# A change to a kernel

A Trainium2 kernel in raw Bass. Each change is traced through the code before it is run; then its result is given, and at the end why.

## The inputs

From the reference program:

~~~python
kernel_name = 'mk_cond_resid_d4_seqx_r8_055f47'
~~~

The reference program's inputs, by name, type and shape:

~~~text
x: float32 [8, 128, 512]
itok_B_2_6: int32 [8]
itok_B_1_7: int32 [8]
itok_B_0_23: int32 [8]
itok_Bx16_0_63: int32 [8, 16]
itok_B_207_1644: int32 [8]
L0_cond_W_gate: float32 [1376, 512]
L0_cond_W_up: float32 [1376, 512]
L0_cond_W_down: float32 [512, 1376]
L0_cond_A_gate: float32 [1, 16, 16, 512]
L0_cond_B_gate: float32 [1, 16, 1376, 16]
L0_cond_A_up: float32 [1, 16, 16, 512]
L0_cond_B_up: float32 [1, 16, 1376, 16]
L0_cond_A_down: float32 [1, 16, 16, 1376]
L0_cond_B_down: float32 [1, 16, 512, 16]
L1_cond_weight: float32 [512, 512]
L1_cond_bias: float32 [512]
L1_cond_lora_a_weights: float32 [8, 16, 512]
L1_cond_lora_b_weights: float32 [8, 512, 16]
L1_cond_scaling_factors: float32 [8]
L2_cond_W: float32 [512, 512]
L2_cond_b: float32 [512]
L2_cond_lora_As: float32 [32, 512, 16]
L2_cond_lora_Bs: float32 [32, 16, 512]
L3_cond_Wq: float32 [4096, 512]
L3_cond_Wk: float32 [1024, 512]
L3_cond_Wv: float32 [1024, 512]
L3_cond_Wo: float32 [512, 4096]
L3_cond_q_norm_w: float32 [128]
L3_cond_k_norm_w: float32 [128]
L3_cond_k_cache: float32 [64, 32, 8, 128]
L3_cond_v_cache: float32 [64, 32, 8, 128]
~~~

## The kernel

This version passes the check below. Parts that the changes do not touch are left out, as marked.

~~~python
from contextlib import ExitStack
import numpy as np
import concourse.bass as bass
from concourse import mybir
F32 = mybir.dt.float32
I32 = mybir.dt.int32
ALU = mybir.AluOpType
ACT = mybir.ActivationFunctionType
AX = mybir.AxisListType
P = 128
B, S, H = 8, 128, 512
KT = H // P
R = 16
F = 1376
FT = -(-F // P)
# ... lines 16 to 19 left out
BLK = 4
NBLK = B // BLK
TB = BLK * S
D, HQ, HK = 128, 32, 8
REP = HQ // HK
PAGES, PSIZE, NPP = 64, 32, 16
L = NPP * PSIZE
LT = L // P
NK = L + S
JT = NK // P
G = 2
NPAIR = HK // G
HP = G * REP
NH = HP + G
SCALE0, SCALE2 = 0.5, 2.0
SCALE = 1.0 / float(np.sqrt(D))
# ... lines 36 to 41 stand in the diff
        self.sem, self.base, self.n = sem, base, 0
    def inc(self, ins):
        self.n += 1
        return ins.then_inc(self.sem, 1)
    def value(self, back=0):
        return self.base + (self.n - back)
def build_program(nc, a):
    x, out = a["x"], a["out"]
    x_scratch = nc.dram_tensor("x3_transposed", [B, P, KT * S], F32).ap()
    ctx = ExitStack()
    with ctx:
        def sem(name):
            return ctx.enter_context(nc.semaphore(name))
        def tensor(scope, name, shape, dt=F32):
            return scope.enter_context(nc.sbuf_tensor(name, shape, dt))
        bank = [ctx.enter_context(nc.psum_tensor(f"bank{i}", [P, 512], F32)) for i in range(2)]
        wide = [ctx.enter_context(nc.psum_tensor(f"wide{i}", [P, 1024], F32)) for i in range(2)]
        tail = [ctx.enter_context(nc.psum_tensor(f"tail{i}", [P, 512], F32)) for i in range(2)]
        ident = tensor(ctx, "ident", [P, P])
        lane = tensor(ctx, "lane", [P, 1], I32)
        lane_f = tensor(ctx, "lane_f", [P, 1])
# ... lines 63 to 70 left out
        seqlens = tensor(ctx, "seqlens", [P, B], I32)
# ... lines 72 to 78 left out
        row_d = tensor(ctx, "row_d", [P, B], I32)
        row_o = tensor(ctx, "row_o", [P, B], I32)
        row_i = tensor(ctx, "row_i", [P, B, KT], I32)
# ... lines 82 to 87 stand in the diff
        s_rows = sem("rows_ready")
        s_scale = sem("scale_gathered")
# ... lines 90 to 157 left out
        for raw_t, wait, dst in ((w1_raw, s_w1, w1T), (w2_raw, s_w2, w2T)):
# ... lines 159 to 173 left out
        with nc.Block() as block:
# ... lines 175 to 255 left out
            def _(dve):
                step = Count(s_dve)
                def then(ins):
                    step.inc(ins)
                    dve.wait_ge(s_dve, step.value())
# ... lines 261 to 288 left out
                v.tensor_scalar(mask2[:, :], hot16[:, :], SCALE2, None, ALU.mult).then_inc(s_rows, 1)
# ... lines 290 to 305 left out
        s_xs = sem("xT_stored")
        s_gu = sem("gate_up_full")
        s_si = sem("silu_ready")
        s_act = sem("act_ready")
        s_yf = sem("layer_out_full")
        s_x1 = sem("x_updated")
        s_res = sem("bias_added")
        m_full = [sem(f"xpose_full{i}") for i in range(2)]
        m_free = [sem(f"xpose_free{i}") for i in range(2)]
        NXT = 4
        NA, NB_ = 2 * NXT, 2 * NXT + 5
        NY = 3 * BLK
# ... lines 318 to 321 left out
        with nc.Block() as block:
            @block.sync
            def _(sp):
# ... lines 325 to 346 stand in the diff
                with pe.Fori(0, NBLK) as t:
# ... lines 348 to 354 stand in the diff
                            for i in range(BLK):
                                last = nc.tensor.transpose(bank[k % 2][:, i * S:(i + 1) * S], xb[:, i, k * P:(k + 1) * P], ident[:, :])
                            full[k % 2].inc(last)
                        begin(0)
                        begin(1)
                    def lora_rows(aT, rhs, rows):
                        begin(1)
                        for k, n in enumerate(rows):
# ... lines 363 to 369 stand in the diff
                        y.inc(nc.tensor.matmul(yb[:, :], lora[:, i * S:(i + 1) * S], loraB[:, :], start=False, stop=True))
                    pe.wait_ge(s_x, t * 16 + 16)
                    transpose_x()
                    lora_rows(lambda k, n: agT[:, k, :], xT, [P] * KT)
# ... lines 374 to 398 stand in the diff
                with act.Fori(0, NBLK) as t:
                    full = Count(m_full[0], t * NA)
                    def copy_x():
                        for k in range(0, KT, 2):
# ... lines 403 to 413 stand in the diff
            @block.vector
            def _(dve):
                v = nc.vector
                with dve.Fori(0, NBLK) as t:
                    full = Count(m_full[1], t * NB_)
                    y = Count(s_yf, t * NY)
                    def arrive():
                        full.n += 1
                        dve.wait_ge(m_full[1], full.value())
                    def copy_x():
                        for k in range(1, KT, 2):
                            arrive()
                            v.tensor_copy(xT[:, k, :], bank[1][:, :]).then_inc(m_free[1], 1)
                    def mask_rows(dst, mask):
                        arrive()
                        v.tensor_tensor(dst[:, :].rearrange("p (b c) -> p b c", b=BLK), bank[1][:, :].rearrange("p (b c) -> p b c", b=BLK),
                                        mask[:, bass.ds(t * BLK, BLK)].rearrange("p (b o) -> p b o", o=1).to_broadcast([P, BLK, S]),
                                        ALU.mult).then_inc(m_free[1], 1)
                    def update(i, base):
# ... lines 433 to 439 stand in the diff
                    for j, n in enumerate(FROWS):
                        dve.wait_ge(s_si, t * FT + j + 1)
                        v.tensor_tensor(actT[0:n, j, :], silu[0:n, j % 2, :], up_bank(j)[0:n, :], ALU.mult).then_inc(s_act, 1)
# ... lines 443 to 445 left out
                    for n, mask in enumerate((mask1, mask2)):
                        copy_x()
                        mask_rows(tg, mask)
                        dve.wait_ge(s_res, t * 2 + n + 1)
# ... lines 450 to 457 stand in the diff
    wo_raw = tensor(ctx, "wo_raw", [P, KT, QW])
    wqT = tensor(ctx, "wqT", [P, KT, QW])
    wkvT = tensor(ctx, "wkvT", [P, KT, 2 * G * D])
    woT = tensor(ctx, "woT", [P, HP, H])
    xTb = tensor(ctx, "xTb", [P, KT, S])
    k_raw = tensor(ctx, "k_raw", [P, LT, G * D])
    vt = tensor(ctx, "vt", [P, JT, G * D])
    rows_now = tensor(ctx, "rows_now", [P, LT], I32)
    qk = tensor(ctx, "qk", [P, NH, D])
    ra = tensor(ctx, "ra", [P, NH, D])
    rb = tensor(ctx, "rb", [P, NH, D])
    qT = tensor(ctx, "qT", [P, G, REP * S])
    kT = tensor(ctx, "kT", [P, G, NK])
    sm = tensor(ctx, "sm", [P, 2, NK])
    pr = tensor(ctx, "pr", [P, HP, NK])
    prT = tensor(ctx, "prT", [P, G, JT, REP * S])
    oT = tensor(ctx, "oT", [P, G, REP * S])
    rope = tensor(ctx, "rope", [P, B, 2, 2, D])
    trig = prT[:, 0, 0:4, :].rearrange("p c (b d) -> p c b d", b=B)
    normw = tensor(ctx, "normw", [P, 2, D])
    freq = tensor(ctx, "freq", [P, D // 2])
    pos = tensor(ctx, "pos", [P, B])
    seq_f = tensor(ctx, "seq_f", [P, B])
    key_no = tensor(ctx, "key_no", [P, NK])
    bias = tensor(ctx, "bias", [P, NK])
    ss = tensor(ctx, "ss", [P, NH])
    var = tensor(ctx, "var", [P, NH])
    rs = tensor(ctx, "rs", [P, NH])
    nt = tensor(ctx, "nt", [P, NH])
    mx = tensor(ctx, "mx", [P, HP])
    nm = tensor(ctx, "nm", [P, HP])
    den = tensor(ctx, "den", [P, HP])
    rden = tensor(ctx, "rden", [P, HP])
    tick = tensor(ctx, "tick", [P, 3])
    s_in = sem("norm_weights_loaded")
    s_w = sem("pair_weights_loaded")
    s_xt = sem("xTb_loaded")
    s_k = sem("cached_keys_loaded")
    s_v = sem("cached_values_loaded")
    s_rowsnow = sem("rows_now_ready")
    s_rowskv = sem("pair_rows_ready")
    s_carry = sem("pool_waits_carried")
    s_keyno = sem("key_numbers_made")
    s_trig = sem("angles_ready")
    s_sincos = sem("sines_ready")
    s_step = sem("dve_step3")
    s_kc = sem("new_keys_copied")
    s_sq = sem("squares_ready")
    s_rope = sem("rotated")
    s_sfull = sem("scores_full")
    s_sfree = sem("scores_masked")
    s_nm = sem("negative_max_ready")
    s_exp = sem("exp_done")
    s_rden = sem("denominator_ready")
    s_p = sem("probs_ready")
    s_pv = sem("values_summed")
    s_o = sem("values_copied")
# ... lines 515 to 526 stand in the diff
        for t in range(2 * G):
            yield [wkv_raw[:, t, k * P:(k + 1) * P] for k in range(KT)], wkvT[:, :, t * P:(t + 1) * P]
        for h in range(HP):
            yield [wo_raw[:, t, h * D:(h + 1) * D] for t in range(KT)], woT[:, h, :].rearrange("p (t c) -> p t c", t=KT)
    k_rows = a["L3_cond_k_cache"].rearrange("a s (e g) d -> (a s e) (g d)", g=G)
# ... lines 532 to 550 stand in the diff
            nc.gpsimd.memset(tick[:, 1:3], 0.0).then_inc(s_keyno, 1)
# ... lines 552 to 561 stand in the diff
                nc.gpsimd.dma_start(wkv_raw[:, G:2 * G, :], a["L3_cond_Wv"][bass.ds(pair * (G * D), G * D)].rearrange("(t p) h -> p t h", p=P)).then_inc(s_w, 16)
# ... lines 563 to 581 stand in the diff
                                                     bass.IndirectOffsetOnAxis(ap=rows_now[:, t:t + 1], axis=0)).then_inc(s_v, 16)
# ... lines 583 to 662 stand in the diff
            act.wait_ge(s_trig, 1)
# ... lines 664 to 724 stand in the diff
            step = Count(s_step)
            def then(ins):
                step.inc(ins)
                dve.wait_ge(s_step, step.value())
# ... lines 729 to 735 stand in the diff
            c1 = np.float32(6.28125)
            c2 = np.float32(np.floor((TWO_PI - float(c1)) * 2.0 ** 21) / 2.0 ** 21)
# ... lines 738 to 751 stand in the diff
            for i in range(2):
                w1 = normw[:, i:i + 1, 0:half].to_broadcast([P, B, half])
# ... lines 754 to 757 left out
                last = v.tensor_tensor(rope[:, :, i, 1, half:D], sin, w1, ALU.mult)
            then(last)
# ... lines 760 to 844 stand in the diff
          "L0_cond_W_gate", "L0_cond_W_up", "L0_cond_W_down", "L0_cond_A_gate", "L0_cond_B_gate", "L0_cond_A_up",
# ... lines 846 to 860 left out
~~~

## The check

Each version is built for the chip and then run in the instruction-level simulator with its race detector on. The run must end, and the outputs must be finite and agree with the reference within bounds. A version can fail by a data race, a semaphore race, a deadlock, NaN or inf, wrong values, a read of memory that it has not written, or a refusal by the build. The simulator fills memory that was never written with NaN and refuses most reads of bytes that still belong to an earlier tile.

## Change 1, to the kernel above

~~~diff
--- before.py
+++ after.py
@@ -36,6 +36,7 @@
 THETA, EPS = 10000.0, 1e-6
 NEG = -1e30
 TWO_PI = 2.0 * np.pi
+FIRST = 1
 ROUND = 1.5 * 2.0 ** 23
 class Count:
     def __init__(self, sem, base=0):
@@ -82,6 +83,7 @@
         row_kv = tensor(ctx, "row_kv", [P, B * LT], I32)
         kv_f = tensor(ctx, "kv_f", [P, B * LT])
         scale1 = tensor(ctx, "scale1", [P, 1])
+        prime = tensor(ctx, "prime", [P, 16])
         x_acc = tensor(ctx, "x_acc", [P, B, H])
         s_const = sem("constants_made")
         s_small = sem("small_loaded")
@@ -325,22 +327,25 @@
                 for t in range(NBLK):
                     if t:
                         sp.wait_ge(s_xa, t)
+                        sp.wait_ge(s_xs, t * (16 * BLK))
                     sp.dma_start(xb[:, :, :], x[t * BLK:(t + 1) * BLK].rearrange("b p h -> p b h")).then_inc(s_x, 16)
-                    sp.wait_ge(m_free[0], (t + 1) * NA)
-                    sp.wait_ge(m_free[1], (t + 1) * NB_)
+                    sp.wait_ge(m_free[0], (t + 1) * NA + FIRST)
+                    sp.wait_ge(m_free[1], (t + 1) * NB_ + FIRST)
                     for i in range(BLK):
                         sp.dma_start(x_scratch[t * BLK + i].rearrange("p (k c) -> p k c", k=KT),
                                      xT[:, :, i * S:(i + 1) * S]).then_inc(s_xs, 16)
                 sp.wait_ge(s_xs, 16 * B)
             @block.gpsimd
             def _(pool):
+                for i, primed in enumerate((m_free[0], m_free[1], s_act, s_x1)):
+                    nc.gpsimd.memset(prime[:, i:i + 1], 0.0).then_inc(primed, FIRST)
                 with pool.Fori(0, NBLK) as t:
                     for n, bias in enumerate((bias1, bias2)):
-                        pool.wait_ge(s_x1, t * NY + BLK * (n + 1))
+                        pool.wait_ge(s_x1, t * NY + BLK * (n + 1) + FIRST)
                         for i in range(BLK):
                             last = nc.gpsimd.tensor_tensor(xres[:, i, :], xb[:, i, :], bias[:, :], ALU.add)
                         last.then_inc(s_res, 1)
-                    pool.wait_ge(s_x1, t * NY + NY)
+                    pool.wait_ge(s_x1, t * NY + NY + FIRST)
                     nc.gpsimd.tensor_copy(x_acc[:, bass.ds(t * BLK, BLK), :], xb[:, :, :]).then_inc(s_xa, 1)
             @block.tensor
             def _(pe):
@@ -348,7 +353,7 @@
                     full = [Count(m_full[0], t * NA), Count(m_full[1], t * NB_)]
                     y = Count(s_yf, t * NY)
                     def begin(i):
-                        pe.wait_ge(m_free[i], full[i].value())
+                        pe.wait_ge(m_free[i], full[i].value() + FIRST)
                     def transpose_x():
                         for k in range(KT):
                             begin(k % 2)
@@ -363,7 +368,7 @@
                             last = nc.tensor.matmul(bank[1][:, :], aT(k, n), rhs[0:n, k, :], start=(k == 0), stop=(k == len(rows) - 1))
                         full[1].inc(last)
                     def layer_out(i, lhs, rhs, rows, lora, loraB):
-                        pe.wait_ge(s_x1, y.value(1) if y.n else y.value())
+                        pe.wait_ge(s_x1, (y.value(1) if y.n else y.value()) + FIRST)
                         yb = tail[y.n % 2]
                         for k, n in enumerate(rows):
                             nc.tensor.matmul(yb[:, :], lhs[0:n, k, i * S:(i + 1) * S], rhs[0:n, k, :], start=(k == 0), stop=False)
@@ -374,25 +379,25 @@
                     lora_rows(lambda k, n: auT[:, k, :], xT, [P] * KT)
                     begin(1)
                     for j, n in enumerate(FROWS):
-                        pe.wait_ge(s_act, t * FT + max(j - 1, 0))
+                        pe.wait_ge(s_act, t * FT + max(j - 1, 0) + FIRST)
                         for w, tl, bT, dst in ((wgT, tg, bgT, gate_bank(j)), (wuT, tu, buT, up_bank(j))):
                             for k in range(KT):
                                 nc.tensor.matmul(dst[0:n, :], w[:, k, j * P:j * P + n], xT[:, k, :], start=(k == 0), stop=False)
                             last = nc.tensor.matmul(dst[0:n, :], bT[:, j * P:j * P + n], tl[:, :], start=False, stop=True)
                         last.then_inc(s_gu, 1)
-                    pe.wait_ge(s_act, t * FT + FT)
+                    pe.wait_ge(s_act, t * FT + FT + FIRST)
                     lora_rows(lambda k, n: adT[0:n, k, :], actT, FROWS)
                     begin(1)
                     for i in range(BLK):
                         layer_out(i, actT, wdT, FROWS, td, bdT)
                     for n, (aT, w, bT) in enumerate(((a1T, w1T, b1T), (a2T, w2T, b2T))):
-                        pe.wait_ge(s_x1, y.value())
+                        pe.wait_ge(s_x1, y.value() + FIRST)
                         transpose_x()
                         lora_rows(lambda k, m: aT[:, k].rearrange("p b r -> p (b r)") if aT is a2T else aT[:, k, :], xT, [P] * KT)
                         begin(1)
                         for i in range(BLK):
                             layer_out(i, xT, w, [P] * KT, tg, bT)
-                    pe.wait_ge(s_x1, y.value())
+                    pe.wait_ge(s_x1, y.value() + FIRST)
                     transpose_x()
             @block.scalar
             def _(act):
@@ -403,11 +408,10 @@
                             full.n += 1
                             act.wait_ge(m_full[0], full.value())
                             nc.scalar.copy(xT[:, k, :], bank[0][:, :]).then_inc(m_free[0], 1)
-                    act.wait_ge(s_xs, t * (16 * BLK))
                     copy_x()
                     for j, n in enumerate(FROWS):
                         act.wait_ge(s_gu, t * FT + j + 1)
-                        act.wait_ge(s_act, t * FT + max(j - 1, 0))
+                        act.wait_ge(s_act, t * FT + max(j - 1, 0) + FIRST)
                         nc.scalar.activation(silu[0:n, j % 2, :], gate_bank(j)[0:n, :], ACT.Silu).then_inc(s_si, 1)
                     for _ in range(NXT - 1):
                         copy_x()
@@ -433,7 +437,6 @@
                         y.n += 1
                         dve.wait_ge(s_yf, y.value())
                         v.tensor_tensor(xb[:, i, :], tail[(y.n - 1) % 2][:, :], base[:, i, :], ALU.add).then_inc(s_x1, 1)
-                    dve.wait_ge(s_xs, t * (16 * BLK))
                     copy_x()
                     mask_rows(tg, mask0)
                     mask_rows(tu, mask0)
@@ -450,8 +453,8 @@
                         for i in range(BLK):
                             update(i, xres)
                     copy_x()
-        build_attention(nc, a, ctx, tensor, sem, bank, wide, tail, ident, lane_f, seqlens, row_kv, x_acc, x_scratch, out)
-def build_attention(nc, a, ctx, tensor, sem, bank, wide, tail, ident, lane_f, seqlens, row_kv, x_acc, x_scratch, out):
+        build_attention(nc, a, ctx, tensor, sem, bank, wide, tail, ident, lane_f, seqlens, row_kv, prime, x_acc, x_scratch, out)
+def build_attention(nc, a, ctx, tensor, sem, bank, wide, tail, ident, lane_f, seqlens, row_kv, prime, x_acc, x_scratch, out):
     QW = HP * D
     wq_raw = tensor(ctx, "wq_raw", [P, HP, H])
     wkv_raw = tensor(ctx, "wkv_raw", [P, 2 * G, H])
@@ -515,12 +518,13 @@
     s_y = sem("out_share_full")
     s_yadd = sem("out_share_added")
     s_out = sem("out_stored")
+    t_full = [sem(f"probs_transposed{i}") for i in range(2)]
+    t_free = [sem(f"probs_copied{i}") for i in range(2)]
     c_full = [sem(f"chunk_full{i}") for i in range(2)]
     c_free = [sem(f"chunk_free{i}") for i in range(2)]
-    WCH = HP + 2 * G + HP
-    UCH = 8 + G * JT
-    assert WCH % 2 == 0 and UCH % 2 == 0
-    WC, UC = WCH // 2, UCH // 2
+    WC = (HP + 2 * G + HP) // 2
+    FRONT, BACK = (5, 4), (1, 1)
+    PAIRC = [WC + B * (FRONT[i] + BACK[i]) for i in range(2)]
     def weight_jobs():
         for t in range(HP):
             yield [wq_raw[:, t, k * P:(k + 1) * P] for k in range(KT)], wqT[:, :, t * P:(t + 1) * P]
@@ -532,19 +536,30 @@
     v_rows = a["L3_cond_v_cache"].rearrange("a s (e g) d -> (a s e) (g d)", g=G)
     def unit(pair, b):
         return pair * B + b
-    def chunk_base(pair, b):
-        return pair * (WC + B * UC) + b * UC + WC
+    def uses(i, pair, b):
+        if isinstance(b, int) and b == 0:
+            return pair * PAIRC[i] + WC
+        return pair * PAIRC[i] + (b - 1) * (FRONT[i] + BACK[i]) + (WC + FRONT[i])
+    def turns(eng, pair, turn):
+        turn(pair, 0, True, False)
+        with eng.Fori(0, B - 1) as last:
+            turn(pair, last + 1, True, True)
+        turn(pair, B, False, True)
     with nc.Block() as block:
         @block.sync
         def _(sp):
             sp.dma_start(normw[:, 0, :], a["L3_cond_q_norm_w"].rearrange("(o d) -> o d", o=1).to_broadcast([P, D])).then_inc(s_in, 16)
             sp.dma_start(normw[:, 1, :], a["L3_cond_k_norm_w"].rearrange("(o d) -> o d", o=1).to_broadcast([P, D])).then_inc(s_in, 16)
             sp.dma_start(freq[:, :], a["inv_freq"].rearrange("(o d) -> o d", o=1).to_broadcast([P, D // 2])).then_inc(s_in, 16)
-            sp.wait_ge(s_yadd, NPAIR * B)
+            sp.wait_ge(s_yadd, NPAIR * B + FIRST)
             sp.dma_start(out.rearrange("b p h -> p b h"), x_acc[:, :, :]).then_inc(s_out, 16)
             sp.wait_ge(s_out, 16)
         @block.gpsimd
         def _(pool):
+            for i, primed in enumerate((s_rowskv, s_sq, s_pv, s_carry, c_free[0], c_free[1], t_free[0], t_free[1],
+                                        s_sfree, s_o, s_yadd, s_rope, s_p)):
+                nc.gpsimd.memset(prime[:, i:i + 1], 0.0).then_inc(primed, FIRST)
+            nc.gpsimd.memset(prime[:, 15:16], 0.0).then_inc(s_sfull, HP)
             nc.gpsimd.iota(key_no[:, 0:L], [[1, L]], base=0, channel_multiplier=0,
                            allow_small_or_imprecise_dtypes=True).then_inc(s_keyno, 1)
             nc.gpsimd.memset(key_no[:, L:NK], -1.0).then_inc(s_keyno, 1)
@@ -552,10 +567,10 @@
             pool.wait_ge(s_keyno, 3)
             NCARRY = 1 + 3 * B
             def carry(n):
-                pool.wait_ge(s_carry, n)
+                pool.wait_ge(s_carry, n + FIRST)
                 nc.gpsimd.tensor_tensor(tick[:, 2:3], tick[:, 1:2], tick[:, 1:2], ALU.add).then_inc(s_carry, 1)
             with pool.Fori(0, NPAIR) as pair:
-                pool.wait_ge(s_sq, pair * (B * G))
+                pool.wait_ge(s_sq, pair * (B * G) + FIRST)
                 carry(pair * NCARRY)
                 nc.gpsimd.dma_start(wq_raw[:, :, :], a["L3_cond_Wq"][bass.ds(pair * QW, QW)].rearrange("(t p) h -> p t h", p=P)).then_inc(s_w, 16)
                 nc.gpsimd.dma_start(wkv_raw[:, 0:G, :], a["L3_cond_Wk"][bass.ds(pair * (G * D), G * D)].rearrange("(t p) h -> p t h", p=P)).then_inc(s_w, 16)
@@ -563,19 +578,18 @@
                 nc.gpsimd.dma_start(wo_raw[:, :, :], a["L3_cond_Wo"][:, bass.ds(pair * QW, QW)].rearrange("(t p) e -> p t e", p=P)).then_inc(s_w, 16)
                 with pool.Fori(0, B) as b:
                     u = unit(pair, b)
-                    pool.wait_ge(s_sq, u * G)
+                    pool.wait_ge(s_sfull, u * HP + 1)
                     carry(pair * NCARRY + b * 3 + 1)
                     nc.gpsimd.dma_start(xTb[:, :, :].rearrange("p k c -> p (k c)"),
                                         x_scratch[bass.ds(b, 1)].rearrange("o p n -> (o p) n")).then_inc(s_xt, 16)
-                    pool.wait_ge(s_rowskv, pair)
+                    pool.wait_ge(s_rowskv, pair + FIRST)
                     nc.gpsimd.tensor_copy(rows_now[:, :], row_kv[:, bass.ds(b * LT, LT)]).then_inc(s_rowsnow, 1)
-                    pool.wait_ge(s_sfull, u * HP)
                     pool.wait_ge(s_rowsnow, u + 1)
                     carry(pair * NCARRY + b * 3 + 2)
                     for t in range(LT):
                         nc.gpsimd.indirect_dma_start(k_raw[:, t, :], None, k_rows,
                                                      bass.IndirectOffsetOnAxis(ap=rows_now[:, t:t + 1], axis=0)).then_inc(s_k, 16)
-                    pool.wait_ge(s_pv, u * G)
+                    pool.wait_ge(s_pv, u * G + FIRST)
                     carry(pair * NCARRY + b * 3 + 3)
                     for t in range(LT):
                         nc.gpsimd.indirect_dma_start(vt[:, t, :], None, v_rows,
@@ -583,80 +597,106 @@
                     pool.wait_ge(s_v, (u + 1) * (16 * LT))
         @block.tensor
         def _(pe):
+            def turn(pair, b, front, back):
+                n, u = unit(pair, b), unit(pair, b - 1)
+                full = [Count(c, uses(i, pair, b)) for i, c in enumerate(c_full)]
+                def begin(i):
+                    pe.wait_ge(c_free[i], full[i].value() + FIRST)
+                def project(i, w, width):
+                    begin(i)
+                    for k in range(KT):
+                        last = nc.tensor.matmul(bank[i][:, 0:width], xTb[:, k, :], w[:, k, :], start=(k == 0), stop=(k == KT - 1))
+                    full[i].inc(last)
+                def transposes(i, pieces):
+                    begin(i)
+                    for c, piece in enumerate(pieces):
+                        last = nc.tensor.transpose(bank[i][:, c * P:(c + 1) * P], piece, ident[:, :])
+                    full[i].inc(last)
+                def probs_of(g, j):
+                    return [pr[:, g * REP + i, j * P:(j + 1) * P] for i in range(REP)]
+                def probs_wide(g, w):
+                    pe.wait_ge(s_p, u * HP + (g + 1) * REP + FIRST)
+                    pe.wait_ge(t_free[w], u * G + g + FIRST)
+                    for c, piece in enumerate(probs_of(g, 2 * w) + probs_of(g, 2 * w + 1)):
+                        last = nc.tensor.transpose(wide[w][:, c * P:(c + 1) * P], piece, ident[:, :])
+                    last.then_inc(t_full[w], 1)
+                def values(g, w):
+                    pe.wait_ge(t_free[w], u * G + g + 1 + FIRST)
+                    for j in (2 * w, 2 * w + 1):
+                        nc.tensor.matmul(tail[g][:, :], vt[:, j, g * D:(g + 1) * D], prT[:, g, j, :], start=(j == 0), stop=False)
+                def values_new(g, i):
+                    begin(i)
+                    j = JT - 1
+                    nc.tensor.matmul(tail[g][:, :], vt[:, j, g * D:(g + 1) * D], prT[:, g, j, :], start=False, stop=True).then_inc(s_pv, 1)
+                def score(h):
+                    if h < 2:
+                        pe.wait_ge(t_free[h], n * G + FIRST)
+                        pe.wait_ge(s_sfree, n * HP + FIRST)
+                    else:
+                        pe.wait_ge(s_sfree, n * HP + (h - 1) + FIRST)
+                    g, i = h // REP, h % REP
+                    q = qT[:, g, i * S:(i + 1) * S]
+                    nc.tensor.matmul(wide[h % 2][:, 0:L], q, kT[:, g, 0:L], start=True, stop=True)
+                    nc.tensor.matmul(wide[h % 2][:, L:NK], q, kT[:, g, L:NK], start=True, stop=True).then_inc(s_sfull, 1)
+                if front:
+                    begin(0)
+                    begin(1)
+                    pe.wait_ge(s_xt, n * 16 + 16)
+                    project(0, wkvT[:, :, 0:G * D], G * D)
+                    project(1, wqT[:, :, 0:REP * D], REP * D)
+                if back:
+                    pe.wait_ge(s_sfree, u * HP + HP + FIRST)
+                    probs_wide(0, 0)
+                    probs_wide(0, 1)
+                    transposes(1, probs_of(0, JT - 1))
+                if front:
+                    project(0, wqT[:, :, REP * D:QW], REP * D)
+                if back:
+                    pe.wait_ge(s_yadd, u + FIRST)
+                    pe.wait_ge(s_v, u * (16 * LT) + 16 * LT)
+                    values(0, 0)
+                    probs_wide(1, 0)
+                    values(0, 1)
+                    probs_wide(1, 1)
+                    values_new(0, 1)
+                    transposes(0, probs_of(1, JT - 1))
+                if front:
+                    pe.wait_ge(s_k, n * (16 * LT) + 16 * LT)
+                    transposes(1, [k_raw[:, t, 0:D] for t in range(LT)])
+                if back:
+                    pe.wait_ge(s_o, u * G + FIRST)
+                    values(1, 0)
+                    values(1, 1)
+                    values_new(1, 0)
+                if front:
+                    transposes(0, [k_raw[:, t, D:2 * D] for t in range(LT)])
+                    project(0, wkvT[:, :, G * D:2 * G * D], G * D)
+                if back:
+                    for h in range(HP):
+                        if h % REP == 0:
+                            pe.wait_ge(s_o, u * G + h // REP + 1 + FIRST)
+                        last = nc.tensor.matmul(tail[0][:, :], oT[:, h // REP, (h % REP) * S:(h % REP + 1) * S], woT[:, h, :],
+                                                start=(h == 0), stop=(h == HP - 1))
+                    last.then_inc(s_y, 1)
+                if front:
+                    pe.wait_ge(s_rope, n * G + 1 + FIRST)
+                    transposes(1, [ra[:, i, :] for i in range(REP)])
+                    transposes(0, [ra[:, REP + i, :] for i in range(G)])
+                    pe.wait_ge(s_rope, n * G + 2 + FIRST)
+                    transposes(1, [ra[:, REP + G + i, :] for i in range(REP)])
+                    begin(0)
+                    begin(1)
+                    for h in range(HP):
+                        score(h)
             with pe.Fori(0, NPAIR) as pair:
-                full = [Count(c, pair * (WC + B * UC)) for c in c_full]
+                full = [Count(c, pair * PAIRC[i]) for i, c in enumerate(c_full)]
                 pe.wait_ge(s_w, pair * 64 + 64)
                 for i, (pieces, _) in enumerate(weight_jobs()):
-                    pe.wait_ge(c_free[i % 2], full[i % 2].value())
+                    pe.wait_ge(c_free[i % 2], full[i % 2].value() + FIRST)
                     for c, piece in enumerate(pieces):
                         last = nc.tensor.transpose(bank[i % 2][:, c * P:(c + 1) * P], piece, ident[:, :])
                     full[i % 2].inc(last)
-                with pe.Fori(0, B) as b:
-                    u = unit(pair, b)
-                    full = [Count(c, chunk_base(pair, b)) for c in c_full]
-                    def begin(i):
-                        pe.wait_ge(c_free[i], full[i].value())
-                    def project(i, w):
-                        begin(i)
-                        for k in range(KT):
-                            last = nc.tensor.matmul(bank[i][:, :], xTb[:, k, :], w[:, k, :], start=(k == 0), stop=(k == KT - 1))
-                        full[i].inc(last)
-                        return last
-                    def transposes(i, pieces):
-                        begin(i)
-                        for c, piece in enumerate(pieces):
-                            last = nc.tensor.transpose(bank[i][:, c * P:(c + 1) * P], piece, ident[:, :])
-                        full[i].inc(last)
-                        return last
-                    def score(h):
-                        if h < 2:
-                            pe.wait_ge(s_sfree, u * HP)
-                        else:
-                            pe.wait_ge(s_sfree, u * HP + (h - 1))
-                        g, i = h // REP, h % REP
-                        q = qT[:, g, i * S:(i + 1) * S]
-                        nc.tensor.matmul(wide[h % 2][:, 0:L], q, kT[:, g, 0:L], start=True, stop=True)
-                        nc.tensor.matmul(wide[h % 2][:, L:NK], q, kT[:, g, L:NK], start=True, stop=True).then_inc(s_sfull, 1)
-                    begin(0)
-                    begin(1)
-                    pe.wait_ge(s_xt, u * 16 + 16)
-                    project(0, wkvT)
-                    project(1, wqT[:, :, 0:REP * D])
-                    project(0, wqT[:, :, REP * D:QW])
-                    pe.wait_ge(s_k, (u + 1) * (16 * LT))
-                    transposes(1, [k_raw[:, t, 0:D] for t in range(LT)])
-                    transposes(0, [k_raw[:, t, D:2 * D] for t in range(LT)])
-                    pe.wait_ge(s_rope, u * G + 1)
-                    transposes(1, [ra[:, i, :] for i in range(REP)])
-                    transposes(0, [ra[:, REP + i, :] for i in range(G)])
-                    begin(0)
-                    begin(1)
-                    for h in range(REP):
-                        score(h)
-                    pe.wait_ge(s_rope, u * G + 2)
-                    transposes(1, [ra[:, REP + G + i, :] for i in range(REP)])
-                    begin(1)
-                    for h in range(REP, HP):
-                        score(h)
-                    for g in range(G):
-                        pe.wait_ge(s_p, u * HP + (g + 1) * REP)
-                        for j in range(JT):
-                            transposes((g * JT + j) % 2, [pr[:, g * REP + i, j * P:(j + 1) * P] for i in range(REP)])
-                        begin(0)
-                        begin(1)
-                        pe.wait_ge(s_o, u * G + g)
-                        if g == 0:
-                            pe.wait_ge(s_v, (u + 1) * (16 * LT))
-                        for j in range(JT):
-                            last = nc.tensor.matmul(tail[0][:, :], vt[:, j, g * D:(g + 1) * D], prT[:, g, j, :], start=(j == 0), stop=(j == JT - 1))
-                        last.then_inc(s_pv, 1)
-                    pe.wait_ge(s_yadd, u)
-                    for h in range(HP):
-                        if h % REP == 0:
-                            pe.wait_ge(s_o, u * G + h // REP + 1)
-                        last = nc.tensor.matmul(tail[1][:, :], oT[:, h // REP, (h % REP) * S:(h % REP + 1) * S], woT[:, h, :],
-                                                start=(h == 0), stop=(h == HP - 1))
-                    last.then_inc(s_y, 1)
+                turns(pe, pair, turn)
         @block.scalar
         def _(act):
             ac = nc.scalar
@@ -664,61 +704,71 @@
             for i in range(2):
                 last = ac.activation(trig[:, 2 + i, :, :], trig[:, i, :, :], ACT.Sin)
             last.then_inc(s_sincos, 1)
+            def turn(pair, b, front, back):
+                n, u = unit(pair, b), unit(pair, b - 1)
+                full0 = Count(c_full[0], uses(0, pair, b))
+                def arrive():
+                    full0.n += 1
+                    act.wait_ge(c_full[0], full0.value())
+                def squares(h0, m):
+                    for h in range(h0, h0 + m):
+                        last = ac.activation(ra[:, h, :], qk[:, h, :], ACT.Square, accum_out=ss[:, h:h + 1])
+                    last.then_inc(s_sq, 1)
+                def copy_probs(g):
+                    act.wait_ge(t_full[0], u * G + g + 1)
+                    ac.copy(prT[:, g, 0:2, :], wide[0][:, :].rearrange("p (j c) -> p j c", j=2)).then_inc(t_free[0], 1)
+                def copy_values(g):
+                    act.wait_ge(s_pv, u * G + g + 1 + FIRST)
+                    ac.copy(oT[:, g, :], tail[g][:, :]).then_inc(s_o, 1)
+                def exponential(h):
+                    act.wait_ge(s_nm, n * HP + h + 1)
+                    if h % REP == 0:
+                        act.wait_ge(s_pv, n * G + FIRST)
+                    ac.activation(pr[:, h, :], sm[:, h % 2, :], ACT.Exp, bias=nm[:, h:h + 1], scale=SCALE,
+                                  accum_out=den[:, h:h + 1]).then_inc(s_exp, 1)
+                def normalise(h):
+                    act.wait_ge(s_rden, n * HP + h + 1)
+                    ac.activation(pr[:, h, :], pr[:, h, :], ACT.Copy, scale=rden[:, h:h + 1]).then_inc(s_p, 1)
+                if front:
+                    arrive()
+                    act.wait_ge(s_rope, n * G + FIRST)
+                    ac.copy(qk[:, REP:REP + G, :], bank[0][:, 0:G * D].rearrange("p (h d) -> p h d", d=D)).then_inc(c_free[0], 1)
+                if back:
+                    copy_probs(0)
+                if front:
+                    act.wait_ge(c_free[0], full0.value() + FIRST)
+                    act.wait_ge(c_free[1], uses(1, pair, b) + 1 + FIRST)
+                    squares(0, REP + G)
+                    arrive()
+                    ac.copy(qk[:, REP + G:NH, :], bank[0][:, :].rearrange("p (h d) -> p h d", d=D)).then_inc(c_free[0], 1)
+                    act.wait_ge(c_free[0], full0.value() + FIRST)
+                    squares(REP + G, REP)
+                if back:
+                    copy_probs(1)
+                    copy_values(0)
+                    arrive()
+                    ac.copy(prT[:, 1, JT - 1, :], bank[0][:, :]).then_inc(c_free[0], 1)
+                    copy_values(1)
+                if front:
+                    arrive()
+                    ac.copy(kT[:, 1, 0:L], bank[0][:, :]).then_inc(c_free[0], 1)
+                    arrive()
+                    ac.copy(vt[:, LT, :], bank[0][:, 0:G * D]).then_inc(c_free[0], 1)
+                    arrive()
+                    ac.copy(kT[:, :, L:NK], bank[0][:, 0:G * S].rearrange("p (g c) -> p g c", g=G)).then_inc(c_free[0], 1)
+                    for h in range(HP):
+                        exponential(h)
+                        if h:
+                            normalise(h - 1)
+                    normalise(HP - 1)
             with act.Fori(0, NPAIR) as pair:
-                full = Count(c_full[0], pair * (WC + B * UC))
+                full = Count(c_full[0], pair * PAIRC[0])
                 for i, (_, dst) in enumerate(weight_jobs()):
                     if i % 2 == 0:
                         full.n += 1
                         act.wait_ge(c_full[0], full.value())
                         ac.copy(dst, bank[0][:, :].rearrange("p (t c) -> p t c", t=KT)).then_inc(c_free[0], 1)
-                with act.Fori(0, B) as b:
-                    u = unit(pair, b)
-                    full0 = Count(c_full[0], chunk_base(pair, b))
-                    def arrive():
-                        full0.n += 1
-                        act.wait_ge(c_full[0], full0.value())
-                    def squares(h0, n):
-                        for h in range(h0, h0 + n):
-                            last = ac.activation(ra[:, h, :], qk[:, h, :], ACT.Square, accum_out=ss[:, h:h + 1])
-                        last.then_inc(s_sq, 1)
-                    arrive()
-                    act.wait_ge(s_rope, u * G)
-                    ac.copy(qk[:, REP:REP + G, :], bank[0][:, 0:G * D].rearrange("p (h d) -> p h d", d=D)).then_inc(s_kc, 1)
-                    ac.copy(vt[:, LT, :], bank[0][:, G * D:2 * G * D]).then_inc(c_free[0], 1)
-                    act.wait_ge(s_kc, u + 1)
-                    act.wait_ge(c_free[1], chunk_base(pair, b) + 1)
-                    squares(0, REP + G)
-                    arrive()
-                    ac.copy(qk[:, REP + G:NH, :], bank[0][:, :].rearrange("p (h d) -> p h d", d=D)).then_inc(c_free[0], 1)
-                    act.wait_ge(c_free[0], full0.value())
-                    squares(REP + G, REP)
-                    arrive()
-                    ac.copy(kT[:, 1, 0:L], bank[0][:, :]).then_inc(c_free[0], 1)
-                    arrive()
-                    ac.copy(kT[:, :, L:NK], bank[0][:, 0:G * S].rearrange("p (g c) -> p g c", g=G)).then_inc(c_free[0], 1)
-                    def exponential(h):
-                        act.wait_ge(s_nm, u * HP + h + 1)
-                        if h % REP == 0:
-                            act.wait_ge(s_pv, u * G)
-                        ac.activation(pr[:, h, :], sm[:, h % 2, :], ACT.Exp, bias=nm[:, h:h + 1], scale=SCALE,
-                                      accum_out=den[:, h:h + 1]).then_inc(s_exp, 1)
-                    def normalise(h):
-                        act.wait_ge(s_rden, u * HP + h + 1)
-                        ac.activation(pr[:, h, :], pr[:, h, :], ACT.Copy, scale=rden[:, h:h + 1]).then_inc(s_p, 1)
-                    def copy_probs(g):
-                        for j in range(JT):
-                            if (g * JT + j) % 2 == 0:
-                                arrive()
-                                ac.copy(prT[:, g, j, :], bank[0][:, :]).then_inc(c_free[0], 1)
-                        act.wait_ge(s_pv, u * G + g + 1)
-                        ac.copy(oT[:, g, :], tail[0][:, :]).then_inc(s_o, 1)
-                    for h in range(HP):
-                        exponential(h)
-                        if h:
-                            normalise(h - 1)
-                    normalise(HP - 1)
-                    for g in range(G):
-                        copy_probs(g)
+                turns(act, pair, turn)
         @block.vector
         def _(dve):
             v = nc.vector
@@ -729,7 +779,7 @@
             dve.wait_ge(s_in, 48)
             v.tensor_copy(seq_f[:, :], seqlens[:, :])
             then(v.tensor_scalar(pos[:, :], seqlens[:, :], lane_f[:, 0:1], None, ALU.add))
-            angle, turns = trig[:, 2, :, :], trig[:, 3, :, :]
+            angle, turned = trig[:, 2, :, :], trig[:, 3, :, :]
             for b in range(B):
                 last = v.tensor_scalar(angle[:, b, :], freq[:, :], pos[:, b:b + 1], None, ALU.mult)
             then(last)
@@ -738,14 +788,14 @@
             c3 = np.float32(TWO_PI - float(c1) - float(c2))
             for i, quarter in ((0, 0.0), (1, 0.25)):
                 red = trig[:, i, :, :]
-                then(v.tensor_scalar(turns, angle, 1.0 / TWO_PI, quarter, ALU.mult, ALU.add))
-                then(v.tensor_scalar(turns, turns, ROUND, ROUND, ALU.add, ALU.subtract))
-                then(v.scalar_tensor_tensor(red, turns, -float(c1), angle, ALU.mult, ALU.add))
-                then(v.scalar_tensor_tensor(red, turns, -float(c2), red, ALU.mult, ALU.add))
-                then(v.scalar_tensor_tensor(red, turns, -float(c3), red, ALU.mult, ALU.add))
+                then(v.tensor_scalar(turned, angle, 1.0 / TWO_PI, quarter, ALU.mult, ALU.add))
+                then(v.tensor_scalar(turned, turned, ROUND, ROUND, ALU.add, ALU.subtract))
+                then(v.scalar_tensor_tensor(red, turned, -float(c1), angle, ALU.mult, ALU.add))
+                then(v.scalar_tensor_tensor(red, turned, -float(c2), red, ALU.mult, ALU.add))
+                then(v.scalar_tensor_tensor(red, turned, -float(c3), red, ALU.mult, ALU.add))
                 then(v.tensor_scalar(red, red, quarter * TWO_PI, 3.1415925, ALU.add, ALU.min))
                 then(v.tensor_scalar(red, red, -3.1415925, None, ALU.max))
-            v.tensor_scalar(turns[:, 0, 0:1], pos[:, 0:1], 0.0, None, ALU.mult).then_inc(s_trig, 1)
+            v.tensor_scalar(turned[:, 0, 0:1], pos[:, 0:1], 0.0, None, ALU.mult).then_inc(s_trig, 1)
             dve.wait_ge(s_sincos, 1)
             half = D // 2
             sin, cos = trig[:, 2, :, :], trig[:, 3, :, :]
@@ -760,85 +810,89 @@
             dve.wait_ge(s_keyno, 2)
             first_steps = step.n
             NSTEP = 33
+            def turn(pair, b, front, back):
+                n, u = unit(pair, b), unit(pair, b - 1)
+                full1 = Count(c_full[1], uses(1, pair, b))
+                at = Count(s_step, n * NSTEP + first_steps)
+                def then(ins):
+                    at.inc(ins)
+                    dve.wait_ge(s_step, at.value())
+                def arrive():
+                    full1.n += 1
+                    dve.wait_ge(c_full[1], full1.value())
+                def rotate(part, h0, m0, kinds):
+                    dve.wait_ge(s_sq, n * G + part + 1 + FIRST)
+                    x_, y_, t_ = var[:, h0:h0 + m0], rs[:, h0:h0 + m0], nt[:, h0:h0 + m0]
+                    then(v.tensor_scalar(x_, ss[:, h0:h0 + m0], 1.0 / D, EPS, ALU.mult, ALU.add))
+                    then(v.tensor_scalar(y_.bitcast(I32), x_.bitcast(I32), -0.5, float(0x5F3759DF), ALU.mult, ALU.add))
+                    for _ in range(4):
+                        then(v.tensor_tensor(t_, y_, y_, ALU.mult))
+                        then(v.scalar_tensor_tensor(t_, t_, -0.5, x_, ALU.mult, ALU.mult))
+                        then(v.scalar_tensor_tensor(y_, t_, 1.5, y_, ALU.add, ALU.mult))
+                    for k0, m, kind in kinds:
+                        q, o, s = qk[:, k0:k0 + m, :], ra[:, k0:k0 + m, :], rb[:, k0:k0 + m, :]
+                        cos_w, sin_w = (rope[:, bass.ds(b, 1), kind, i, :] for i in range(2))
+                        v.tensor_tensor(o, q, cos_w.to_broadcast([P, m, D]), ALU.mult)
+                        v.tensor_tensor(s[:, :, 0:half], q[:, :, half:D], sin_w[:, :, 0:half].to_broadcast([P, m, half]), ALU.mult)
+                        last = v.tensor_tensor(s[:, :, half:D], q[:, :, 0:half], sin_w[:, :, half:D].to_broadcast([P, m, half]), ALU.mult)
+                    then(last)
+                    o, s = ra[:, h0:h0 + m0, :], rb[:, h0:h0 + m0, :]
+                    then(v.tensor_tensor(o, o, s, ALU.add))
+                    v.tensor_tensor(o, o, y_.rearrange("p (h o) -> p h o", o=1).to_broadcast([P, m0, D]), ALU.mult).then_inc(s_rope, 1)
+                def copy_probs(g):
+                    dve.wait_ge(t_full[1], u * G + g + 1)
+                    v.tensor_copy(prT[:, g, 2:4, :], wide[1][:, :].rearrange("p (j c) -> p j c", j=2)).then_inc(t_free[1], 1)
+                def mask_max(h):
+                    if h >= 2:
+                        dve.wait_ge(s_exp, n * HP + h - 1)
+                    dve.wait_ge(s_sfull, n * HP + h + 1 + HP)
+                    v.memset(tick[:, 0:1], 0.0)
+                    v.tensor_tensor_reduce(sm[:, h % 2, :], wide[h % 2][:, 0:NK], bias[:, :], 1.0, -3.0e38, ALU.add, ALU.max,
+                                           mx[:, h:h + 1]).then_inc(s_sfree, 1)
+                    dve.wait_ge(s_sfree, n * HP + h + 1 + FIRST)
+                    v.tensor_scalar(nm[:, h:h + 1], mx[:, h:h + 1], -SCALE, None, ALU.mult).then_inc(s_nm, 1)
+                def reciprocal(h):
+                    dve.wait_ge(s_exp, n * HP + h + 1)
+                    v.reciprocal(rden[:, h:h + 1], den[:, h:h + 1]).then_inc(s_rden, 1)
+                if front:
+                    then(v.tensor_scalar(bias[:, :], key_no[:, :], seq_f[:, bass.ds(b, 1)], NEG, ALU.is_ge, ALU.mult))
+                    arrive()
+                    v.tensor_copy(qk[:, 0:REP, :], bank[1][:, :].rearrange("p (h d) -> p h d", d=D)).then_inc(c_free[1], 1)
+                if back:
+                    copy_probs(0)
+                    arrive()
+                    v.tensor_copy(prT[:, 0, JT - 1, :], bank[1][:, :]).then_inc(c_free[1], 1)
+                if front:
+                    rotate(0, 0, REP + G, ((0, REP, 0), (REP, G, 1)))
+                if back:
+                    copy_probs(1)
+                if front:
+                    arrive()
+                    v.tensor_copy(kT[:, 0, 0:L], bank[1][:, :]).then_inc(c_free[1], 1)
+                    rotate(1, REP + G, REP, ((REP + G, REP, 0),))
+                if back:
+                    dve.wait_ge(s_y, u + 1)
+                    now = x_acc[:, bass.ds(b - 1, 1), :]
+                    v.tensor_tensor(now, tail[0][:, :].rearrange("p (o h) -> p o h", o=1), now, ALU.add).then_inc(s_yadd, 1)
+                if front:
+                    for g in range(G):
+                        arrive()
+                        v.tensor_copy(qT[:, g, :], bank[1][:, :]).then_inc(c_free[1], 1)
+                    dve.wait_ge(s_p, n * HP + FIRST)
+                    for h in range(HP):
+                        mask_max(h)
+                        if h:
+                            reciprocal(h - 1)
+                    reciprocal(HP - 1)
+                    assert at.n == NSTEP, at.n
             with dve.Fori(0, NPAIR) as pair:
-                full = Count(c_full[1], pair * (WC + B * UC))
+                full = Count(c_full[1], pair * PAIRC[1])
                 for i, (_, dst) in enumerate(weight_jobs()):
                     if i % 2 == 1:
                         full.n += 1
                         dve.wait_ge(c_full[1], full.value())
                         v.tensor_copy(dst, bank[1][:, :].rearrange("p (t c) -> p t c", t=KT)).then_inc(c_free[1], 1)
-                with dve.Fori(0, B) as b:
-                    u = unit(pair, b)
-                    full1 = Count(c_full[1], chunk_base(pair, b))
-                    at = Count(s_step, u * NSTEP + first_steps)
-                    def then(ins):
-                        at.inc(ins)
-                        dve.wait_ge(s_step, at.value())
-                    def arrive():
-                        full1.n += 1
-                        dve.wait_ge(c_full[1], full1.value())
-                    def rotate(part, h0, n, kinds):
-                        dve.wait_ge(s_sq, u * G + part + 1)
-                        x_, y_, t_ = var[:, h0:h0 + n], rs[:, h0:h0 + n], nt[:, h0:h0 + n]
-                        then(v.tensor_scalar(x_, ss[:, h0:h0 + n], 1.0 / D, EPS, ALU.mult, ALU.add))
-                        then(v.tensor_scalar(y_.bitcast(I32), x_.bitcast(I32), -0.5, float(0x5F3759DF), ALU.mult, ALU.add))
-                        for _ in range(4):
-                            then(v.tensor_tensor(t_, y_, y_, ALU.mult))
-                            then(v.scalar_tensor_tensor(t_, t_, -0.5, x_, ALU.mult, ALU.mult))
-                            then(v.scalar_tensor_tensor(y_, t_, 1.5, y_, ALU.add, ALU.mult))
-                        for k0, m, kind in kinds:
-                            q, o, s = qk[:, k0:k0 + m, :], ra[:, k0:k0 + m, :], rb[:, k0:k0 + m, :]
-                            cos_w, sin_w = (rope[:, bass.ds(b, 1), kind, i, :] for i in range(2))
-                            v.tensor_tensor(o, q, cos_w.to_broadcast([P, m, D]), ALU.mult)
-                            v.tensor_tensor(s[:, :, 0:half], q[:, :, half:D], sin_w[:, :, 0:half].to_broadcast([P, m, half]), ALU.mult)
-                            last = v.tensor_tensor(s[:, :, half:D], q[:, :, 0:half], sin_w[:, :, half:D].to_broadcast([P, m, half]), ALU.mult)
-                        then(last)
-                        o, s = ra[:, h0:h0 + n, :], rb[:, h0:h0 + n, :]
-                        then(v.tensor_tensor(o, o, s, ALU.add))
-                        v.tensor_tensor(o, o, y_.rearrange("p (h o) -> p h o", o=1).to_broadcast([P, n, D]), ALU.mult).then_inc(s_rope, 1)
-                    def mask_max(h):
-                        if h >= 2:
-                            dve.wait_ge(s_exp, u * HP + h - 1)
-                        dve.wait_ge(s_sfull, u * HP + h + 1)
-                        v.memset(tick[:, 0:1], 0.0)
-                        v.tensor_tensor_reduce(sm[:, h % 2, :], wide[h % 2][:, 0:NK], bias[:, :], 1.0, -3.0e38, ALU.add, ALU.max,
-                                               mx[:, h:h + 1]).then_inc(s_sfree, 1)
-                        dve.wait_ge(s_sfree, u * HP + h + 1)
-                        v.tensor_scalar(nm[:, h:h + 1], mx[:, h:h + 1], -SCALE, None, ALU.mult).then_inc(s_nm, 1)
-                    def reciprocal(h):
-                        dve.wait_ge(s_exp, u * HP + h + 1)
-                        v.reciprocal(rden[:, h:h + 1], den[:, h:h + 1]).then_inc(s_rden, 1)
-                    then(v.tensor_scalar(bias[:, :], key_no[:, :], seq_f[:, bass.ds(b, 1)], NEG, ALU.is_ge, ALU.mult))
-                    arrive()
-                    v.tensor_copy(qk[:, 0:REP, :], bank[1][:, :].rearrange("p (h d) -> p h d", d=D)).then_inc(c_free[1], 1)
-                    rotate(0, 0, REP + G, ((0, REP, 0), (REP, G, 1)))
-                    arrive()
-                    v.tensor_copy(kT[:, 0, 0:L], bank[1][:, :]).then_inc(c_free[1], 1)
-                    arrive()
-                    v.tensor_copy(qT[:, 0, :], bank[1][:, :]).then_inc(c_free[1], 1)
-                    dve.wait_ge(s_p, u * HP)
-                    mask_max(0)
-                    mask_max(1)
-                    reciprocal(0)
-                    rotate(1, REP + G, REP, ((REP + G, REP, 0),))
-                    for h in range(2, REP):
-                        mask_max(h)
-                        reciprocal(h - 1)
-                    arrive()
-                    v.tensor_copy(qT[:, 1, :], bank[1][:, :]).then_inc(c_free[1], 1)
-                    for h in range(REP, HP):
-                        mask_max(h)
-                        reciprocal(h - 1)
-                    reciprocal(HP - 1)
-                    for g in range(G):
-                        for j in range(JT):
-                            if (g * JT + j) % 2 == 1:
-                                arrive()
-                                v.tensor_copy(prT[:, g, j, :], bank[1][:, :]).then_inc(c_free[1], 1)
-                    dve.wait_ge(s_y, u + 1)
-                    now = x_acc[:, bass.ds(b, 1), :]
-                    v.tensor_tensor(now, tail[1][:, :].rearrange("p (o h) -> p o h", o=1), now, ALU.add).then_inc(s_yadd, 1)
-                    assert at.n == NSTEP, at.n
+                turns(dve, pair, turn)
                 dve.wait_ge(s_v, (pair + 1) * (B * 16 * LT))
                 v.tensor_scalar(row_kv[:, :], row_kv[:, :], 1.0, None, ALU.add).then_inc(s_rowskv, 1)
 _NAMES = ["x", "itok_B_2_6", "itok_B_1_7", "itok_B_0_23", "itok_Bx16_0_63", "itok_B_207_1644",
~~~

### Trace

1. Hunks in order.
- `FIRST = 1` and `prime` [P, 16] are new; `prime` adds 64 bytes per partition.
- First block: SP gains a wait on `s_xs`, while ACT and DVE lose theirs. Pool primes `m_free[0]`, `m_free[1]`, `s_act`, `s_x1`; waits on them gain `+ FIRST`.
- Attention: `t_full`/`t_free` are new; chunk counts become `FRONT`, `BACK`, `PAIRC`; `uses` and `turns` are added.
- Pool primes 13 semaphores by 1 and `s_sfull` by HP. The `xTb` and `k_raw` reloads now hang on `s_sfull`.
- PE, ACT and DVE become `turn`, with unit b in front and unit b-1 in back. Probabilities go through `wide`; values go to `tail[0]` and `tail[1]`; the out share goes to `tail[0]`.
- `turns` in the trig code is renamed `turned`.

2. Constants: REP=4, G=2, HP=8, NH=10, L=512, LT=4, NK=640, JT=5, NPAIR=4, WC=10, PAIRC=(10+8·6, 10+8·5)=(58, 50). PSUM holds 2 + 2·2 + 2 = 8 banks, unchanged.

3. First block: who protects `xT` from being overwritten while it is still stored? At t=1 SP runs `sp.wait_ge(s_xs, t * (16 * BLK))`, 64, which is all four stores, before the `xb` load. PE needs `s_x`, and the ACT/DVE copies need `m_full` from PE. The order is transitive, so the two removed waits are covered.

4. Are the shifted counts right there? NA=8 copies on bank 0 per t; SP waits for 9, then 17. PE's first `begin` waits for 1, which is the prime. `s_act` at j=0 waits for 1, and DVE's first increment follows `s_si`, from an ACT that already waited. `s_x1` is waited by PE before any `s_yf`. No DVE increment can stand in for a prime.

5. Chunk counts in a full turn, in PE order.
- Bank 0: K projection, second q projection, probs(1,4), `k_raw` high, V projection, new keys: 6 = 5+1.
- Bank 1: first q projection, probs(0,4), `k_raw` low, q0, q1: 5 = 4+1.
- ACT's arrivals: `qk` keys, `qk` second q, `prT[1,4]`, `kT[1]`, `vt[LT]`, new `kT`. DVE's: `qk` first q, `prT[0,4]`, `kT[0]`, `qT[0]`, `qT[1]`. Both match.
- `uses(0)`: b=0 gives 10, b=1 gives 15, b=2 gives 21, b=8 gives 57; turn 8 adds one, reaching 58 = PAIRC. Bank 1: 10, 14, 19, and 49+1=50. They close on the last trip.

6. `NSTEP = 33`: one for `bias`, then each rotate has 2 + 12 + 1 + 1 = 16. 1+32=33. Turn 8 steps nothing, and n does not reach the counter there.

7. Can the Pool reload `xTb` too early? `pool.wait_ge(s_sfull, u * HP + 1)`: at u=0 the prime of 8 meets 1. At u=1, 9 = 8 + the first score of unit 0. PE issues `project(0, wkvT[:, :, G * D:2 * G * D], G * D)` and both `k_raw` transposes before that score, and the TensorE page says matmuls complete in program order. Both buffers are finished. At u=8 the wait is 65, the first score of unit 7, so this holds across pairs.

8. `vt` and `rows_now`: `pool.wait_ge(s_pv, u * G + FIRST)` needs all values matmuls of earlier units. PE's back half of unit u-1 runs in turn u and needs only `s_v` for u-1. Pool has by then issued `xTb` and keys of u, so there is no cycle. `s_v` at the loop end and the `s_sfull` wait (past `s_k`) free `rows_now`. `vt[:, LT, :]` of unit n is overwritten by ACT only after `copy_values(1)`, thus after both `values_new`.

9. `wide` is shared by scores and probability transposes. PE waits `s_sfree, u * HP + HP + FIRST` before the transposes, so DVE has read all eight scores. For g=1, `t_free[w] >= u*2+2`. `score(0)` and `score(1)` wait `t_free[h] >= n*2+1`: 1 at n=0, 3 at n=1, which are both copies of unit 0. Eight 128-column pieces fill 1024 columns exactly. ACT reads only `wide[0]` and DVE only `wide[1]` in that phase, so ACT and DVE do not meet in a bank.

10. `tail[0]`: `s_yadd >= u+1` precedes `values(0, 0)`. The out share waits `s_o >= 2u+2`, so ACT has copied the values out. DVE reads after `s_y`. `tail[1]` is guarded by `s_o >= 2u+1`. The accumulation start/stop spans j=0..4 with only other banks written in between; the PSUM page makes the clear per bank, so the sums survive.

11. `prT`: `values(g, w)` waits `t_free[w] >= u*2+g+2`, ACT's or DVE's copy; the fifth piece is behind `begin(1)` or `begin(0)`. `trig` shares `prT[:, 0, 0:4]`, but its last reader is followed by `then(last)` long before turn 1. `pr` is overwritten after `s_pv >= 2n+1`, past all transposes of n-1.

12. Deadlock, middle turn: PE's probs(0,4) needs DVE's `qk` copy, which is first in DVE. The second q projection needs ACT's key copy, which needs only old `s_rope`. probs(1,4) needs ACT's second q copy, after squares that need DVE's copy. `values(1, 1)` needs DVE's `copy_probs(1)`, after rotate 0, which needs the first squares. `values_new(1, 0)` needs ACT's `copy_values(0)`, already signalled. q1's transpose needs DVE's `qT[0]`, after `s_y`, which PE has already issued. Turns 0 and 8 drop one half of this. No cycle appears.

13. Could a prime and a later increment swap? The doubtful one is `s_o`: PE waits for 1 after ACT may already have added one. But Pool's queue is FIFO, and its `s_o` memset stands before the `s_sfull` memset, whose value Pool itself waits on before the `xTb` load that starts PE. The prime is ordered ahead. `s_sfull` is likewise primed before any score; DVE's 9+h cannot be met without it.

14. Legality: `.then_inc(s_sfull, HP)` adds 8 from a compute instruction. The Trainium skill overview says compute semaphores increment by 1, so refusal is conceivable, though nothing printed shows the builder checking it. The memsets are Pool on SBUF, columns 0–12 and 15 of 16. PSUM reads are by ACT and DVE only.

15. Pair change: weights reload after `s_sq` = 16·pair+1, past their transposes; `wqT`, `wkvT`, `woT` are rewritten only after PE's turn 8. `s_rowskv` comes after all `s_v`. The final SP wait is 33 = 32+1.

16. Weighing: no fault was found. The riskiest access is the early `xTb`/`k_raw` reload, closed by `pool.wait_ge(s_sfull, u * HP + 1)` with the prime of 8. The residual doubt is the increment by 8. The forecast is a pass.

Verdict before the run: it passes the check (chance of passing: 83 in 100).

### Result

The version passed the check.

## Why change 1 passed

A near version failed with a data race:

~~~text
RaceCondition: Single-core race (core 0)
READ(xTb) without proper synchronization with prior op WRITE(xTb) that updates xTb_loaded to 32, but this READ only waited on xTb_loaded >= 16. The prior op is SDMA packets on SWDGE queue 0 (qPoolDynamic) engines 0,1,2,3,4,5,6,7,8,9,10,11,12,13,14,15 (#83 on engine 0).
Prior Instruction I-1744 :  PL DMACopy out=[dt.float32@xTb_set:[[512, 128], [1, 512]], R64[Pool_bcreg0_lo:Pool_bcreg0_hi]] in=[dt.float32@x3_transposed_set:R[Pool_tmp_1742][[512, 128], [1, 512]], R64[Pool_bcreg0_lo:Pool_bcreg0_hi]] queue=qPoolDynamic mode=Copy oob_is_err=True cce_op=AluOpType.bypass single_packet=False ant_dge_precooked=False  update:S[xTb_loaded]+=16
[cut]
~~~

From that version to this one:

~~~diff
--- before.py
+++ after.py
@@ -557,7 +557,8 @@
         @block.gpsimd
         def _(pool):
-            for i, primed in enumerate((s_rowskv, s_sq, s_sfull, s_pv, s_carry, c_free[0], c_free[1], t_free[0], t_free[1],
+            for i, primed in enumerate((s_rowskv, s_sq, s_pv, s_carry, c_free[0], c_free[1], t_free[0], t_free[1],
                                         s_sfree, s_o, s_yadd, s_rope, s_p)):
                 nc.gpsimd.memset(prime[:, i:i + 1], 0.0).then_inc(primed, FIRST)
+            nc.gpsimd.memset(prime[:, 15:16], 0.0).then_inc(s_sfull, HP)
             nc.gpsimd.iota(key_no[:, 0:L], [[1, L]], base=0, channel_multiplier=0,
                            allow_small_or_imprecise_dtypes=True).then_inc(s_keyno, 1)
@@ -578,5 +579,5 @@
                 with pool.Fori(0, B) as b:
                     u = unit(pair, b)
-                    pool.wait_ge(s_sq, u * G + FIRST)
+                    pool.wait_ge(s_sfull, u * HP + 1)
                     carry(pair * NCARRY + b * 3 + 1)
                     nc.gpsimd.dma_start(xTb[:, :, :].rearrange("p k c -> p (k c)"),
@@ -584,5 +585,4 @@
                     pool.wait_ge(s_rowskv, pair + FIRST)
                     nc.gpsimd.tensor_copy(rows_now[:, :], row_kv[:, bass.ds(b * LT, LT)]).then_inc(s_rowsnow, 1)
-                    pool.wait_ge(s_sfull, u * HP + FIRST)
                     pool.wait_ge(s_rowsnow, u + 1)
                     carry(pair * NCARRY + b * 3 + 2)
@@ -846,5 +846,5 @@
                     if h >= 2:
                         dve.wait_ge(s_exp, n * HP + h - 1)
-                    dve.wait_ge(s_sfull, n * HP + h + 1 + FIRST)
+                    dve.wait_ge(s_sfull, n * HP + h + 1 + HP)
                     v.memset(tick[:, 0:1], 0.0)
                     v.tensor_tensor_reduce(sm[:, h % 2, :], wide[h % 2][:, 0:NK], bias[:, :], 1.0, -3.0e38, ALU.add, ALU.max,
~~~

The easiest break was the next unit's `xTb` load overwriting `xTb` before PE had finished reading it. This version splits V off: `project(0, wkvT[:, :, G * D:2 * G * D], G * D)` now comes after the second q projection and the key transposes. Before the change, K and V were projected together first, so `pool.wait_ge(s_sq, u * G)` covered every read.

`pool.wait_ge(s_sfull, u * HP + 1)` keeps it right. With the prime of 8, unit 1 waits for 9, the first score of unit 0. PE issues all `xTb` and `k_raw` readers of unit 0 before that score, and matmuls complete in program order (TensorE page). The same wait precedes the key loads, so the separate wait could go. DVE's `+ HP` matches the prime.

The near version waited `s_sq, u * G + FIRST`, which the second squares satisfy. Those follow the second q projection, not the V projection. Its message names a read that waited for `xTb_loaded >= 16` against a write raising it to 32: likely unit 0's V projection against unit 1's load, though the reader's line is not printed. The deciding rule, that a buffer's reload must be ordered after its last reader, comes from the code and the message.

The trace in hindsight. Step 7 decided it: it finds the V projection as a late `xTb` reader and places it before the first score; 9 at u=1 and 65 at u=8 recount correctly. One wording is false, in step 13: "the `xTb` load that starts PE". PE starts on `pe.wait_ge(s_w, pair * 64 + 64)` with weight transposes; only its turns wait on `s_xt`. The conclusion stands, since the first scores and value sums come after that load. The doubt in step 14 is settled for build and simulator: `.then_inc(s_sfull, HP)` was accepted, although the overview page gives 1 for compute semaphores; a chip run is not run. No finding rested on left-out lines.

To carry over. When a change moves a reader of a reloaded buffer later in an engine's order, check that the wait before the reload follows that last reader, and recount the semaphore value with its prime.
